# Eight-layer hybrid of causal, linear, retention and softmax attention with feed-forward blocks

A Trainium2 kernel in Tile, and a series of changes to it. Each change is traced through the code, then its result is given.

The kernel keeps four groups of 512 tokens resident in SBUF as `x[g]` and runs eight layers over each group, every layer a Python generator that yields between stages. The driver loop keeps at most two groups in `active` and advances each by one `next` per pass, so the code of two groups is interleaved; `HEADS_NEXT` and `TAIL` hold the younger group back in the head layers. TensorE does the projections, scores and transposes into PSUM tiles of tags `two`, `one` and `held`; ScalarE and VectorE drain them, and with GpSimd combine the results in tagged SBUF tiles. `retention` and `softmax_attention` spread their sixteen heads over 32-row blocks of `spreads[g % 2]` by DMA, and softmax puts the negative row maximum beside the queries in row 8 so that `weights` subtracts it inside the matmul. Tracked accesses generate all semaphores, following the order in which the code is written.

## The kernel

This version passes the check below.

~~~python
from contextlib import ExitStack
import numpy as np
import concourse.bass as bass
import concourse.tile as tile
from concourse import mybir
from concourse.masks import make_identity
from concourse._compat import with_exitstack
F32 = mybir.dt.float32
I32 = mybir.dt.int32
AF = mybir.ActivationFunctionType
ALU = mybir.AluOpType
AX = mybir.AxisListType
P = 128
B, S, D = 8, 256, 128
GROUPS = 4
NT = 4
N = NT * P
HEADS = 16
KDIM = 8
VDIM = 16
VONE = VDIM + 1
ONES = 16
EPS = 1e-5
MASKED = -1e30
PAIRS = [(b, h2) for b in range(2) for h2 in range(HEADS // 2)]
HEADS_NEXT = "heads"
TAIL = "tail"
@with_exitstack
def hybrid(ctx: ExitStack, tc: tile.TileContext, t: dict, out: bass.AP):
    nc = tc.nc
    const = ctx.enter_context(tc.tile_pool(name="const", bufs=1))
    work = ctx.enter_context(tc.tile_pool(name="work", bufs=2))
    work3 = ctx.enter_context(tc.tile_pool(name="work3", bufs=3))
    small = ctx.enter_context(tc.tile_pool(name="small", bufs=4))
    psum = ctx.enter_context(tc.tile_pool(name="psum", bufs=2, space=bass.MemoryType.PSUM))
    def two_banks():
        return psum.tile([P, 2, N], F32, tag="two", name="ps_two")
    def one_bank():
        return psum.tile([P, N], F32, tag="one", name="ps_one", bufs=3)
    def held_bank():
        return psum.tile([P, N], F32, tag="held", name="ps_held", bufs=1)
    def load(name, shape, src=None, dtype=F32):
        tl = const.tile(shape, dtype, tag=name, name=f"c_{name}")
        nc.sync.dma_start(tl, t[name] if src is None else src)
        return tl
    def load_row(name, n):
        tl = const.tile([P, n], F32, tag=name, name=f"c_{name}")
        nc.scalar.dma_start(tl, t[name].partition_broadcast(P))
        return tl
    x = []
    x_in = t["x"].rearrange("(g t p) d -> g p t d", p=P, t=NT)
    x_out = out.rearrange("b s d -> (b s) d").rearrange("(g t p) d -> g p t d", p=P, t=NT)
    for g in range(GROUPS):
        x.append(const.tile([P, NT, D], F32, tag=f"x{g}", name=f"x{g}"))
    nc.sync.dma_start(x[0], x_in[0])
    w_qkv1 = load("a_qkv1", [P, 3, 64])
    for g in range(1, GROUPS):
        nc.sync.dma_start(x[g], x_in[g])
    w_v2 = load("a_v2", [64, D])
    w1 = load("f_w1", [P, 512])
    w2 = load("f_w2", [P, 4, D], t["f_w2"].rearrange("(c p) d -> p c d", p=P))
    w_tpg = load("b_tpg", [P, 192])
    w_ret_qk = load("r_qk", [P, 4, P])
    rot_tab = load("r_tab", [P, 4, S])
    w_ret_vg = load("r_vg", [P, 512])
    w_ret_o = load("r_o", [P, 2, D], t["r_o"].rearrange("(c p) d -> p c d", p=P))
    wi_gate = load("g_gate", [P, 384], dtype=I32)
    wi_up = load("g_up", [P, 384], dtype=I32)
    wi_down = load("g_down", [P, 3, D], t["g_down"].rearrange("(c p) d -> p c d", p=P), dtype=I32)
    w_lora = load("l_w", [P, 3, P])
    lora_a = load("l_a", [8, 3, P])
    lora_b = load("l_b", [8, 3, P])
    w_lora_o = load("l_o", [P, D])
    b1 = const.tile([P, 4], F32, tag="f_b1", name="c_f_b1")
    nc.scalar.dma_start(b1, t["f_b1"])
    b2 = load_row("f_b2", D)
    gamma = load_row("f_gamma", D)
    beta = load_row("f_beta", D)
    b_ret_qk = const.tile([P, 4], F32, tag="r_qkb", name="c_r_qkb")
    nc.scalar.dma_start(b_ret_qk, t["r_qkb"])
    b_ret_vg = load_row("r_vgb", 512)
    b_ret_o = load_row("r_ob", D)
    b_lora_o = load_row("l_ob", D)
    ident = const.tile([P, P], F32, tag="ident", name="ident")
    make_identity(nc, ident)
    minus_half = const.tile([P, 32], F32, tag="mhalf", name="mhalf")
    nc.gpsimd.memset(minus_half, -0.5)
    causal_add = const.tile([P, 3, P], F32, tag="causal_add", name="causal_add")
    nc.gpsimd.memset(causal_add, 0.0)
    causal_mul = const.tile([P, 1, P], F32, tag="causal_mul", name="causal_mul")
    nc.gpsimd.memset(causal_mul, 1.0)
    for c in (0, 2):
        nc.gpsimd.affine_select(
            out=causal_add[:, c, :], in_=causal_add[:, c, :], compare_op=ALU.is_ge,
            fill=MASKED, base=0, pattern=[[-1, P]], channel_multiplier=1,
        )
    nc.gpsimd.affine_select(
        out=causal_mul[:, 0, :], in_=causal_mul[:, 0, :], compare_op=ALU.is_ge,
        fill=0.0, base=0, pattern=[[1, P]], channel_multiplier=-1,
    )
    chunk_mul = const.tile([P, 64], F32, tag="chunk_mul", name="chunk_mul")
    for e in range(2):
        half = slice(64 * e, 64 * e + 64)
        nc.gpsimd.tensor_copy(chunk_mul[half, :], causal_mul[half, 0, half])
    causal_add = causal_add.rearrange("p a b -> p (a b)")
    own_head = const.tile([P, HEADS, VONE], F32, tag="own_head", name="own_head")
    nc.gpsimd.memset(own_head, 1.0)
    for step, base in ((-KDIM, 0), (KDIM, KDIM - 1)):
        nc.gpsimd.affine_select(
            out=own_head, in_=own_head, compare_op=ALU.is_ge, fill=0.0, base=base,
            pattern=[[step, HEADS], [0, VONE]], channel_multiplier=1 if base == 0 else -1,
        )
    values32 = []
    for g in range(2):
        values32.append(const.tile([P, NT, HEADS, 32], F32, tag=f"v{g}", name=f"values32_{g}"))
        nc.gpsimd.memset(values32[g], 1.0)
    spreads = []
    for g in range(2):
        spreads.append(const.tile([P, 4, 2, N], F32, tag=f"spread{g}", name=f"spread{g}"))
        nc.gpsimd.memset(spreads[g][:, :, 0, :], 0.0)
        nc.gpsimd.memset(spreads[g][:, :, 1, :], 1.0)
    def dequantised(wi):
        w = wi.bitcast(F32)
        nc.vector.tensor_copy(w, wi)
        nc.vector.tensor_scalar_mul(w, w, float(np.float32(1.0 / 127.0)))
        return w
    def prepare_ffn_int():
        return (
            dequantised(wi_gate),
            dequantised(wi_up),
            dequantised(wi_down),
        )
    def prepare_lora():
        w = w_lora
        ps = one_bank()
        for i in range(3):
            nc.tensor.matmul(
                ps[:, i * P : (i + 1) * P], lora_a[:, i, :], lora_b[:, i, :], start=True, stop=True
            )
        nc.vector.scalar_tensor_tensor(
            w.rearrange("p i d -> p (i d)"), ps[:, : 3 * P], 2.0,
            w_lora.rearrange("p i d -> p (i d)"), ALU.mult, ALU.add,
        )
        nc.vector.tensor_scalar_mul(w[:, 0, :], w[:, 0, :], float(KDIM**-0.5))
        return w
    def centre_values():
        for w in (w_ret_vg, b_ret_vg):
            v = w[:, : HEADS * VDIM].rearrange("p (h d) -> p h d", h=HEADS)
            mean = const.tile([P, HEADS], F32, tag="r_mean", name="r_mean")
            nc.vector.tensor_reduce(mean, v, AX.X, ALU.add)
            nc.vector.scalar_tensor_tensor(
                v, spread_over(mean, VDIM), -1.0 / VDIM, v, ALU.mult, ALU.add
            )
    def flat(tl):
        return tl.rearrange("p a b -> p (a b)")
    def tokens(row, n):
        return row.unsqueeze(1).to_broadcast([P, n, row.shape[1]])
    def layernorm(src):
        stats = small.tile([P, NT, 6], F32, tag="ln_stats", name="ln_stats")
        mv = small.tile([P, NT, 2], F32, tag="ln_mv", name="ln_mv")
        rstd = small.tile([P, NT], F32, tag="ln_rstd", name="ln_rstd")
        y = work3.tile([P, NT, D], F32, tag="ln_y", name="ln_y")
        for i in range(NT):
            nc.vector.bn_stats(stats[:, i, :], src[:, i, :])
            nc.vector.bn_aggr(mv[:, i, :], stats[:, i, :])
        inverse_root(rstd, mv[:, :, 1], 1.0)
        yield
        for i in range(NT):
            nc.vector.tensor_scalar(
                y[:, i, :], src[:, i, :], mv[:, i, 0:1], rstd[:, i : i + 1], ALU.subtract, ALU.mult
            )
        return y
    def inverse_root(rstd, var, scale):
        nc.vector.tensor_scalar(rstd, var, scale, EPS, ALU.mult, ALU.add)
        nc.gpsimd.tensor_tensor(rstd, rstd, minus_half[:, : rstd.shape[1]], ALU.pow)
    def newton_root(r, a):
        t = small.tile(list(a.shape), F32, tag="root_t", name="root_t")
        nc.vector.tensor_scalar(
            t.bitcast(I32), a.bitcast(I32), 1, None, ALU.logical_shift_right
        )
        nc.vector.tensor_scalar(
            r.bitcast(I32), t.bitcast(I32), -1.0, float(0x5F3759DF), ALU.mult, ALU.add
        )
        for _ in range(3):
            nc.vector.tensor_tensor(t, r, r, ALU.mult)
            nc.vector.scalar_tensor_tensor(t, t, -0.5, a, ALU.mult, ALU.mult)
            nc.vector.scalar_tensor_tensor(r, t, 1.5, r, ALU.add, ALU.mult)
    def transposed(y):
        ps = one_bank()
        for i in range(NT):
            nc.tensor.transpose(ps[:, i * P : (i + 1) * P], y[:, i, :], ident)
        yT = work3.tile([P, N], F32, tag="yT", name="yT")
        nc.scalar.copy(yT, ps)
        yield
        return yT
    def normalised(g):
        y = yield from layernorm(x[g])
        return (yield from transposed(y))
    def add_row_to(g, row):
        nc.gpsimd.tensor_tensor(x[g], x[g], tokens(row, NT), ALU.add)
    def add_to(g, tiles, ps):
        xs = flat(x[g][:, tiles, :])
        nc.vector.tensor_tensor(xs, ps, xs, ALU.add)
    def causal_attention(g):
        yT = yield from normalised(g)
        qk = work.tile([64, 2, N], F32, tag="a_qk", name="a_qk")
        v1T = work.tile([64, N], F32, tag="a_v1T", name="a_v1T")
        ps = two_banks()
        for i in range(2):
            nc.tensor.matmul(ps[:64, i, :], w_qkv1[:, i, :], yT, start=True, stop=True)
        nc.vector.tensor_copy(qk, ps[:64])
        ps = one_bank()
        nc.tensor.matmul(ps[:64, :], w_qkv1[:, 2, :], yT, start=True, stop=True)
        nc.scalar.copy(v1T, ps[:64, :])
        yield
        values = work.tile([P, NT, D], F32, tag="values", name="a_values")
        ps = one_bank()
        for i in range(NT):
            nc.tensor.matmul(
                ps[:, i * P : (i + 1) * P], v1T[:, i * P : (i + 1) * P], w_v2, start=True, stop=True
            )
        nc.scalar.copy(flat(values), ps)
        yield
        for b in range(2):
            at = b * S
            blocks = ((0, 0, P), (P, P, 3 * P))
            ps = one_bank()
            for q0, lo, hi in blocks:
                nc.tensor.matmul(
                    ps[:, lo:hi], qk[:, 0, at + q0 : at + q0 + P], qk[:, 1, at : at + hi - lo],
                    start=True, stop=True,
                )
            s = work.tile([P, 3 * P], F32, tag="rows0", name="a_s")
            nc.vector.scalar_tensor_tensor(s, ps[:, : 3 * P], 0.125, causal_add, ALU.mult, ALU.add)
            nmax = small.tile([P, 2], F32, tag="a_nmax", name="a_nmax")
            sums = small.tile([P, 2], F32, tag="a_sums", name="a_sums")
            p = work.tile([P, 3 * P], F32, tag="rows1", name="a_p")
            for i, (q0, lo, hi) in enumerate(blocks):
                nc.vector.tensor_reduce(nmax[:, i : i + 1], s[:, lo:hi], AX.X, ALU.max, negate=True)
                nc.scalar.activation(
                    p[:, lo:hi], s[:, lo:hi], AF.Exp, bias=nmax[:, i : i + 1],
                    accum_out=sums[:, i : i + 1],
                )
            nc.vector.reciprocal(sums, sums)
            yield
            ps = held_bank()
            for i in range(3):
                nc.tensor.transpose(ps[:, i * P : (i + 1) * P], p[:, i * P : (i + 1) * P], ident)
            pT = work.tile([P, 3 * P], F32, tag="rows2", name="a_pT")
            nc.scalar.copy(pT, ps[:, : 3 * P])
            yield
            ps = one_bank()
            nc.tensor.matmul(ps[:, :P], pT[:, :P], values[:, 2 * b, :], start=True, stop=True)
            nc.tensor.matmul(
                ps[:, P:S], pT[:, P : 2 * P], values[:, 2 * b, :], start=True, stop=False
            )
            nc.tensor.matmul(
                ps[:, P:S], pT[:, 2 * P :], values[:, 2 * b + 1, :], start=False, stop=True
            )
            for i in range(2):
                xs = x[g][:, 2 * b + i, :]
                nc.vector.scalar_tensor_tensor(
                    xs, ps[:, i * P : (i + 1) * P], sums[:, i : i + 1], xs, ALU.mult, ALU.add
                )
    def linear_attention(g):
        yT = yield from normalised(g)
        thetaT = work.tile([32, N], F32, tag="b_thetaT", name="b_thetaT")
        ps = one_bank()
        nc.tensor.matmul(ps[:32, :], w_tpg[:, :32], yT, start=True, stop=True)
        nc.scalar.mul(thetaT, ps[:32, :], float(D**-0.5))
        pg = work.tile([P, NT, 160], F32, tag="rows3", name="b_pg")
        ps = two_banks()
        for i in range(NT):
            nc.tensor.matmul(
                ps[:, i // 2, (i % 2) * 160 : (i % 2) * 160 + 160], yT[:, i * P : (i + 1) * P],
                w_tpg[:, 32:], start=True, stop=True,
            )
        nc.vector.tensor_copy(pg.rearrange("p (a b) f -> p a (b f)", a=2), ps[:, :, :320])
        yield
        m = work.tile([32, 2, D], F32, tag="b_m", name="b_m")
        ps = one_bank()
        for b in range(2):
            for i in range(2):
                nc.tensor.matmul(
                    ps[:32, b * D : (b + 1) * D], pg[:, 2 * b + i, :32], pg[:, 2 * b + i, 32:],
                    start=(i == 0), stop=(i == 1),
                )
        nc.scalar.copy(flat(m), ps[:32, : 2 * D])
        yield
        ps = one_bank()
        for i in range(NT):
            nc.tensor.matmul(
                ps[:, i * D : (i + 1) * D], thetaT[:, i * P : (i + 1) * P], m[:, i // 2, :],
                start=True, stop=True,
            )
        add_to(g, slice(0, NT), ps)
    def ffn_relu(g):
        y = yield from layernorm(x[g])
        yT = yield from transposed(y)
        hT = work.tile([P, 4, N], F32, tag="hT", name="f_hT")
        for c2 in range(2):
            ps = two_banks()
            for k in range(2):
                c = 2 * c2 + k
                nc.tensor.matmul(ps[:, k, :], w1[:, c * P : (c + 1) * P], yT, start=True, stop=True)
            nc.scalar.activation(
                hT[:, 2 * c2, :], ps[:, 0, :], AF.Relu, bias=b1[:, 2 * c2 : 2 * c2 + 1]
            )
            nc.vector.tensor_scalar(
                hT[:, 2 * c2 + 1, :], ps[:, 1, :], b1[:, 2 * c2 + 1 : 2 * c2 + 2], 0.0,
                ALU.add, ALU.max,
            )
        nc.gpsimd.tensor_tensor(y, y, tokens(b2, NT), ALU.add)
        add_row_to(g, beta)
        yield
        ps = one_bank()
        for i in range(NT):
            for c in range(4):
                nc.tensor.matmul(
                    ps[:, i * D : (i + 1) * D], hT[:, c, i * P : (i + 1) * P], w2[:, c, :],
                    start=(c == 0), stop=(c == 3),
                )
        z = work.tile([P, NT, D], F32, tag="rows3", name="f_z")
        nc.vector.tensor_tensor(flat(z), ps, flat(y), ALU.add)
        yield
        zn = yield from layernorm(z)
        nc.gpsimd.tensor_tensor(zn, zn, tokens(gamma, NT), ALU.mult)
        nc.vector.tensor_tensor(flat(x[g]), flat(x[g]), flat(zn), ALU.add)
    def spread_heads(qk, g):
        spread = spreads[g % 2]
        for h in range(HEADS):
            i, j = h % 4, h // 4
            nc.sync.dma_start(
                spread[32 * i : 32 * i + KDIM, j, :, :], qk[KDIM * h : KDIM * (h + 1), :, :]
            )
        return spread
    def by_query(o):
        oT = work.tile([P, 2 * S], F32, tag="rows0", name="h_oT")
        nc.vector.tensor_copy(oT, o)
        ps = one_bank()
        for m in range(2):
            for j in range(2):
                nc.tensor.transpose(
                    ps[:, (2 * m + j) * P : (2 * m + j + 1) * P],
                    oT[:, j * S + m * P : j * S + (m + 1) * P], ident,
                )
        return ps.rearrange("p (h c) -> p h c", c=32)
    def of_heads(y, half):
        return y.rearrange("p (m h) d -> p m h d", m=2)[:, :, 8 * half : 8 * half + 8, :]
    def spread_over(a, n):
        return a.unsqueeze(2).to_broadcast([P, a.shape[1], n])
    def retention(g):
        yT = yield from normalised(g)
        add_row_to(g, b_ret_o)
        qk = work.tile([P, 2, N], F32, tag="qk", name="qk")
        for i in range(2):
            ps = two_banks()
            part = []
            for k in range(2):
                n = 2 * i + k
                nc.tensor.matmul(ps[:, k, :], w_ret_qk[:, n, :], yT, start=True, stop=True)
                r = work.tile([P, N], F32, tag=f"rows{k}", name=f"r_rot{k}")
                nc.vector.scalar_tensor_tensor(
                    r.rearrange("p (b s) -> p b s", b=2),
                    ps[:, k, :].rearrange("p (b s) -> p b s", b=2), b_ret_qk[:, n : n + 1],
                    tokens(rot_tab[:, n, :], 2), ALU.add, ALU.mult,
                )
                part.append(r)
            nc.gpsimd.tensor_tensor(qk[:, i, :], part[0], part[1], ALU.add)
        heads = spread_heads(qk, g)
        v = values32[g % 2]
        gate = work.tile([P, NT, 256], F32, tag="r_gate", name="r_gate")
        for i in range(NT):
            ps = one_bank()
            nc.tensor.matmul(ps, yT[:, i * P : (i + 1) * P], w_ret_vg, start=True, stop=True)
            nc.vector.tensor_tensor(
                v[:, i, :, :VDIM], ps[:, :256].rearrange("p (h d) -> p h d", h=HEADS),
                b_ret_vg[:, :256].rearrange("p (h d) -> p h d", h=HEADS), ALU.add,
            )
            nc.vector.tensor_tensor(gate[:, i, :], ps[:, 256:], b_ret_vg[:, 256:], ALU.add)
        nc.scalar.activation(flat(gate), flat(gate), AF.Silu)
        yield HEADS_NEXT
        def scores(b):
            s = work.tile([P, 4, 8, 64], F32, tag="hT", name="r_s")
            for i2 in range(2):
                ps = two_banks()
                for jt in range(8):
                    for e in range(2):
                        for k in range(2):
                            rows = slice(32 * (2 * i2 + k), 32 * (2 * i2 + k) + KDIM)
                            at = b * S + (jt % 2) * P + 64 * e
                            nc.tensor.matmul(
                                ps[64 * e : 64 * e + 64, k, 64 * jt : 64 * jt + 64],
                                heads[rows, jt // 2, 1, at : at + 64],
                                heads[rows, jt // 2, 0, at : at + 64], start=True, stop=True,
                            )
                nc.vector.tensor_tensor(
                    s[:, 2 * i2 : 2 * i2 + 2, :, :].rearrange("p i n q -> p (i n) q"),
                    ps.rearrange("p k (n q) -> p (k n) q", q=64), tokens(chunk_mul, 16), ALU.mult,
                )
            return s
        def states(b):
            ps = one_bank()
            for m in range(2):
                at = b * S + m * P
                nc.tensor.transpose(ps[:, m * P : (m + 1) * P], qk[:, 1, at : at + P], ident)
            k = work.tile([P, 2, P], F32, tag="l_y", name="r_k")
            nc.scalar.copy(flat(k), ps[:, : 2 * P])
            yield
            state = work.tile([P, 3, HEADS, VONE], F32, tag="r_state", name="r_state")
            for n, pieces in enumerate((((0, 64),), ((0, P),), ((0, P), (1, 64)))):
                ps = one_bank()
                for c, (m, rows) in enumerate(pieces):
                    nc.tensor.matmul(
                        ps[:, : HEADS * VONE], k[:rows, m, :], v[:rows, 2 * b + m, :, :VONE],
                        start=(c == 0), stop=(c == len(pieces) - 1),
                    )
                nc.vector.tensor_tensor(
                    state[:, n, :, :], ps[:, : HEADS * VONE].rearrange("p (h d) -> p h d", h=HEADS),
                    own_head, ALU.mult,
                )
            return state
        def weighted(b, s, state):
            o = work3.tile([P, 4, HEADS, VONE], F32, tag="probs", name="r_o", bufs=4)
            o, sq = o[:, :2, :, :], o[:, 2:, :, :]
            for m in range(2):
                ps = held_bank()
                for e in range(2):
                    if m + e > 0:
                        at = b * S + m * P + 64 * e
                        nc.tensor.matmul(
                            ps[64 * e : 64 * e + 64, : HEADS * VONE], qk[:, 0, at : at + 64],
                            state[:, 2 * m + e - 1, :, :], start=True, stop=False,
                        )
                for h in range(HEADS):
                    for e in range(2):
                        half = slice(64 * e, 64 * e + 64)
                        alone = m + e == 0
                        nc.tensor.matmul(
                            ps[half, VONE * h : VONE * (h + 1)], s[half, h % 4, h // 4 * 2 + m, :],
                            v[half, 2 * b + m, h, :VONE], start=alone,
                            stop=alone or h == HEADS - 1,
                        )
                of = ps[:, : HEADS * VONE]
                nc.scalar.copy(o[:, m, :, :].rearrange("p h d -> p (h d)"), of)
                nc.scalar.activation(
                    sq[:, m, :, :].rearrange("p h d -> p (h d)"), of, AF.Square
                )
            return o, sq
        def finished(b, o, sq):
            o, sq = (a.rearrange("p m h d -> p (m h) d") for a in (o, sq))
            stat = small.tile([P, 3, 2 * HEADS], F32, tag="r_stat", name="r_stat")
            den, var, root = (stat[:, n, :] for n in range(3))
            nc.vector.tensor_scalar(
                den, sq[:, :, VDIM], 1.0, float(VDIM * EPS), ALU.max, ALU.mult
            )
            nc.vector.tensor_reduce(var, sq[:, :, :VDIM], AX.X, ALU.add)
            nc.vector.tensor_tensor(var, var, den, ALU.add)
            newton_root(root, var)
            y = work.tile([P, 2 * HEADS, VDIM], F32, tag="rows2", name="r_y")
            nc.vector.scalar_tensor_tensor(
                y, o[:, :, :VDIM], float(VDIM**0.5), spread_over(root, VDIM), ALU.mult, ALU.mult
            )
            nc.gpsimd.tensor_tensor(flat(y), flat(y), flat(gate[:, 2 * b : 2 * b + 2, :]), ALU.mult)
            yield
            ps = one_bank()
            yf = flat(y)
            for c in range(2):
                for m in range(2):
                    nc.tensor.transpose(
                        ps[:, c * S + m * P : c * S + (m + 1) * P],
                        yf[:, m * 256 + c * P : m * 256 + (c + 1) * P], ident,
                    )
            oT = work.tile([P, 2, S], F32, tag="oT", name="r_oT")
            nc.scalar.copy(flat(oT), ps)
            yield
            ps = one_bank()
            for m in range(2):
                for c in range(2):
                    nc.tensor.matmul(
                        ps[:, m * D : (m + 1) * D], oT[:, c, m * P : (m + 1) * P], w_ret_o[:, c, :],
                        start=(c == 0), stop=(c == 1),
                    )
            add_to(g, slice(2 * b, 2 * b + 2), ps[:, : 2 * D])
        def sequence(b):
            s = scores(b)
            yield
            state = yield from states(b)
            yield
            o, sq = weighted(b, s, state)
            yield
            yield from finished(b, o, sq)
        first, second = sequence(0), sequence(1)
        next(first)
        yield
        next(first)
        going = [first, second]
        while going:
            yield
            going = [part for part in going if next(part, going) is not going]
    def ffn_silu(g, w_gate, w_up, w_down):
        yT = yield from normalised(g)
        hT = work.tile([P, 3, N], F32, tag="hT", name="g_hT")
        for c in range(3):
            ps = two_banks()
            cols = slice(c * P, (c + 1) * P)
            nc.tensor.matmul(ps[:, 0, :], w_gate[:, cols], yT, start=True, stop=True)
            nc.tensor.matmul(ps[:, 1, :], w_up[:, cols], yT, start=True, stop=True)
            nc.scalar.activation(hT[:, c, :], ps[:, 0, :], AF.Silu)
            nc.vector.tensor_tensor(hT[:, c, :], ps[:, 1, :], hT[:, c, :], ALU.mult)
            if c > 0:
                yield
        ps = one_bank()
        for i in range(NT):
            for c in range(3):
                nc.tensor.matmul(
                    ps[:, i * D : (i + 1) * D], hT[:, c, i * P : (i + 1) * P], w_down[:, c, :],
                    start=(c == 0), stop=(c == 2),
                )
        add_to(g, slice(0, NT), ps)
    def softmax_attention(g, w):
        yT = yield from normalised(g)
        add_row_to(g, b_lora_o)
        qk = work.tile([P, 2, N], F32, tag="qk", name="qk")
        ps = two_banks()
        for i in range(2):
            nc.tensor.matmul(ps[:, i, :], w[:, i, :], yT, start=True, stop=True)
        nc.scalar.copy(flat(qk), flat(ps))
        qk = spread_heads(qk, g)
        v = values32[g % 2]
        ps = one_bank()
        for i in range(NT):
            nc.tensor.matmul(
                ps[:, i * D : (i + 1) * D], yT[:, i * P : (i + 1) * P], w[:, 2, :],
                start=True, stop=True,
            )
        nc.scalar.copy(
            v[:, :, :, :KDIM].rearrange("p t h d -> p (t h) d"),
            ps.rearrange("p (n d) -> p n d", d=KDIM),
        )
        yield HEADS_NEXT
        def place(h):
            return slice(32 * (h % 4), 32 * (h % 4) + KDIM), h // 4
        def scores(b, h2):
            ps = two_banks()
            for m in range(2):
                for k in range(2):
                    rows, j = place(2 * h2 + k)
                    nc.tensor.matmul(
                        ps[:, k, m * S : (m + 1) * S],
                        qk[rows, j, 0, b * S + m * P : b * S + (m + 1) * P],
                        qk[rows, j, 1, b * S : (b + 1) * S], start=True, stop=True,
                    )
                yield
            h = 2 * h2 % 8
            nc.vector.tensor_reduce(
                nmax[b, h2 // 4][:, :, h : h + 2].rearrange("p m h -> p h m"),
                ps.rearrange("p k (m s) -> p k m s", m=2), AX.X, ALU.max, negate=True,
            )
        def beside_queries(b, half):
            ps = one_bank()
            nc.tensor.transpose(ps[:16, :P], flat(nmax.pop((b, half))), ident)
            rows = small.tile([16, P], F32, tag="l_rows", name="l_rows")
            nc.vector.tensor_copy(rows, ps[:16, :P])
            for m in range(2):
                for j in range(2):
                    nc.sync.dma_start(
                        qk[KDIM : P : 32, 2 * half + j, 0, b * S + m * P : b * S + (m + 1) * P],
                        rows[8 * m + 4 * j : 8 * m + 4 * j + 4, :],
                    )
        def weights(b, h2):
            ps = [one_bank() for _ in range(2)]
            for c in range(2):
                for k in range(2):
                    rows, j = place(2 * h2 + k)
                    rows = slice(rows.start, rows.start + 32)
                    nc.tensor.matmul(
                        ps[k][:, c * S : (c + 1) * S],
                        qk[rows, j, 1, b * S + c * P : b * S + (c + 1) * P],
                        qk[rows, j, 0, b * S : (b + 1) * S], start=True, stop=True,
                    )
                yield
            p = work3.tile([P, 2, N], F32, tag="probs", name="l_p", bufs=4)
            for k in range(2):
                nc.scalar.activation(p[:, k, :], ps[k], AF.Exp)
            return p
        def weighted(b, pairs, o):
            for c in range(2):
                for k in range(2):
                    for h2, p in pairs:
                        h = 2 * h2 + k
                        i, j = h % 4, h // 4
                        nc.tensor.matmul(
                            o[32 * i : 32 * (i + 1), (j % 2) * S : (j % 2 + 1) * S],
                            v[:, 2 * b + c, h, :], p[:, k, c * S : (c + 1) * S],
                            start=(c == 0), stop=(c == 1),
                        )
        def divided(o, y, half):
            ps = by_query(o)
            rsum = small.tile([P, 16], F32, tag="l_rsum", name="l_rsum")
            nc.vector.reciprocal(rsum, ps[:, :, ONES])
            nc.vector.tensor_tensor(
                of_heads(y, half), ps[:, :, :KDIM].rearrange("p (m h) d -> p m h d", m=2),
                spread_over(rsum, KDIM).rearrange("p (m h) d -> p m h d", m=2), ALU.mult,
            )
        def finished(b, y):
            ps = one_bank()
            yf = flat(y)
            for m in range(2):
                nc.tensor.transpose(ps[:, m * P : (m + 1) * P], yf[:, m * D : (m + 1) * D], ident)
            oT = work.tile([P, S], F32, tag="oT", name="l_oT")
            nc.scalar.copy(oT, ps[:, :S])
            yield
            ps = one_bank()
            for m in range(2):
                nc.tensor.matmul(
                    ps[:, m * D : (m + 1) * D], oT[:, m * P : (m + 1) * P], w_lora_o,
                    start=True, stop=True,
                )
            add_to(g, slice(2 * b, 2 * b + 2), ps[:, : 2 * D])
        LAG = 6
        nmax, made, ends = {}, [], []
        for n in range(len(PAIRS) + LAG + 2):
            first, second = None, None
            if n < len(PAIRS):
                b, h2 = PAIRS[n]
                if h2 % 4 == 0:
                    nmax[b, h2 // 4] = small.tile([P, 2, 8], F32, tag="l_nmax", name="l_nmax")
                first = scores(b, h2)
            if 0 <= n - LAG < len(PAIRS):
                second = weights(*PAIRS[(n - LAG) ^ 1])
            p = None
            for _ in range(3):
                for steps in (first, second):
                    try:
                        if steps is not None:
                            next(steps)
                    except StopIteration as stop:
                        p = stop.value if steps is second else p
            if n < len(PAIRS) and h2 % 4 == 3:
                beside_queries(b, h2 // 4)
            if len(made) == 2:
                b, h2 = PAIRS[n - LAG - 2]
                if h2 == 0:
                    y = work.tile([P, 2 * HEADS, KDIM], F32, tag="l_y", name="l_y")
                if h2 % 4 == 0:
                    o = held_bank()
                weighted(b, made, o)
                if h2 % 4 == 2:
                    divided(o, y, h2 // 4)
                if h2 == 6:
                    ends.append(finished(b, y))
                made = []
            if p is not None:
                made.append((PAIRS[(n - LAG) ^ 1][1], p))
            for end in ends:
                next(end, None)
            yield TAIL if n >= len(PAIRS) - 1 else None
        yield from ends[-1]
    def last(g, *w):
        yield from ffn_silu(g, *w)
        nc.sync.dma_start(x_out[g], x[g])
    def parts():
        for layer in (causal_attention, ffn_relu, linear_attention, ffn_relu):
            for g in range(GROUPS):
                yield g, layer(g)
        w_ffn = prepare_ffn_int()
        w_eff = prepare_lora()
        centre_values()
        for g in range(GROUPS):
            yield g, retention(g)
        for g in range(GROUPS):
            yield g, ffn_silu(g, *w_ffn)
        for g in range(GROUPS):
            yield g, softmax_attention(g, w_eff)
        for g in range(GROUPS):
            yield g, last(g, *w_ffn)
    todo = parts()
    upcoming = next(todo, None)
    active = {}
    while upcoming or active:
        while upcoming and len(active) < 2 and upcoming[0] not in active:
            active[upcoming[0]] = (upcoming[1], None)
            upcoming = next(todo, None)
        for g, (part, said) in list(active.items()):
            oldest = next(iter(active))
            if said == HEADS_NEXT and g != oldest and active[oldest][1] != TAIL:
                continue
            try:
                active[g] = (part, next(part))
            except StopIteration:
                del active[g]
def _retention_tables():
    idx = np.arange(S, dtype=np.float32)
    half = (1.0 / np.power(10000.0, np.linspace(0.0, 1.0, KDIM // 2))).astype(np.float32)
    angle = (idx[None, :] * np.repeat(half, 2)[:, None]).astype(np.float64)
    sign = np.where(np.arange(KDIM) % 2 == 0, -1.0, 1.0)[:, None]
    cos, sin = np.cos(angle), np.sin(angle) * sign
    m = np.arange(S, dtype=np.float64)
    tab = np.empty((HEADS, KDIM, 4, S))
    for h in range(HEADS):
        log_decay = np.log1p(-(2.0 ** (-5.0 - h)))
        norm = np.sqrt(np.cumsum(np.exp(m * log_decay)))
        of_q = np.exp(m * log_decay) / norm
        of_k = np.exp(-m * log_decay) * KDIM**-0.5
        for n, (f, r) in enumerate(((of_q, cos), (of_q, sin), (of_k, cos), (of_k, sin))):
            tab[h, :, n, :] = f[None, :] * r
    return tab.reshape(P, 4, S).astype(np.float32)
def _layout(i):
    def swapped(a):
        return a.reshape(*a.shape[:-1], -1, 2)[..., ::-1].reshape(a.shape)
    q, qb, k, kb = (i[f"L1_attn_a_{n}"] for n in ("q_w", "q_b", "k_w", "k_b"))
    lora = "qkv"
    return {
        "x": i["L0_attn_a_x"].reshape(B * S, D),
        "a_qkv1": np.stack([i[f"L0_attn_a_{n}"] for n in ("w_q", "w_k", "w_v1")], 1),
        "a_v2": i["L0_attn_a_w_v2"],
        "f_w1": i["L0_ffn_w1"][0],
        "f_w2": i["L0_ffn_w2"][0],
        "f_b1": i["L0_ffn_b1"][0].reshape(4, P).T,
        "f_b2": i["L0_ffn_b2"][0],
        "f_gamma": i["L0_ffn_gamma"],
        "f_beta": i["L0_ffn_beta"],
        "b_tpg": np.concatenate([i[f"L0_attn_b_W_{n}"] for n in ("theta", "phi", "g")], 0).T,
        "r_qk": np.stack([q, swapped(q), k, swapped(k)], 1),
        "r_qkb": np.stack([qb, swapped(qb), kb, swapped(kb)], 1),
        "r_tab": _retention_tables(),
        "r_vg": np.concatenate([i["L1_attn_a_v_w"], i["L1_attn_a_g_w"]], 1),
        "r_vgb": np.concatenate([i["L1_attn_a_v_b"], i["L1_attn_a_g_b"]]),
        "r_o": i["L1_attn_a_o_w"],
        "r_ob": i["L1_attn_a_o_b"],
        "g_gate": i["L1_ffn_w_gate"].T,
        "g_up": i["L1_ffn_w_up"].T,
        "g_down": i["L1_ffn_w_down"].T,
        "l_w": np.stack([i[f"L1_attn_b_W{n}"].T for n in lora], 1),
        "l_a": np.stack([i[f"L1_attn_b_A{n}"].T for n in lora], 1),
        "l_b": np.stack([i[f"L1_attn_b_B{n}"] for n in lora], 1),
        "l_o": i["L1_attn_b_Wo"].T,
        "l_ob": i["L1_attn_b_bo"],
    }
def kernel(**inputs):
    import concourse.bacc as bacc
    from concourse.bass_utils import run_bass_kernel_spmd
    nc = bacc.Bacc("TRN2", target_bir_lowering=False, num_devices=1)
    arrays, t = {}, {}
    for name, a in _layout({k: np.asarray(v) for k, v in inputs.items()}).items():
        a = np.ascontiguousarray(a)
        arrays[f"in_{name}"] = a
        t[name] = nc.dram_tensor(
            f"in_{name}", a.shape, mybir.dt.from_np(a.dtype), kind="ExternalInput"
        ).ap()
    out = nc.dram_tensor("out", (B, S, D), F32, kind="ExternalOutput").ap()
    with tile.TileContext(nc) as tc:
        hybrid(tc, t, out)
    return run_bass_kernel_spmd(nc, [arrays], core_ids=[0]).results[0]["out"]
~~~

## The check

Each version is built for the chip and then run in the instruction-level simulator with its race detector on. The run must end, and the outputs must be finite and agree with the reference within bounds. A version can fail by a data race (a PSUM bank conflict among them), a semaphore race, a deadlock, NaN or inf, wrong values, a read of memory that it has not written, or a refusal by the build. The simulator fills memory that was never written with NaN and refuses most reads of bytes that still belong to an earlier tile. Tile gives a tile its slot at its first write; tiles of one tag take their slots in the order in which the code first writes them, while other ready work may be reordered; a deadlock over slots is found when the kernel is built.

## Change 1, to the kernel above

~~~diff
--- before.py
+++ after.py
@@ -387,7 +387,7 @@
                 for jt in range(8):
                     for e in range(2):
                         for k in range(2):
-                            rows = slice(32 * (2 * i2 + k), 32 * (2 * i2 + k) + KDIM)
+                            rows = slice(32 * (2 * i2 + k), 32 * (2 * i2 + k) + 32)
                             at = b * S + (jt % 2) * P + 64 * e
                             nc.tensor.matmul(
                                 ps[64 * e : 64 * e + 64, k, 64 * jt : 64 * jt + 64],
@@ -539,8 +539,9 @@
             ps.rearrange("p (n d) -> p n d", d=KDIM),
         )
         yield HEADS_NEXT
+        nc.sync.dma_start(qk[KDIM:P:32, :, 0, :], qk[KDIM + 1 : P : 32, :, 0, :])
         def place(h):
-            return slice(32 * (h % 4), 32 * (h % 4) + KDIM), h // 4
+            return slice(32 * (h % 4), 32 * (h % 4) + 32), h // 4
         def scores(b, h2):
             ps = two_banks()
             for m in range(2):
@@ -573,7 +574,6 @@
             for c in range(2):
                 for k in range(2):
                     rows, j = place(2 * h2 + k)
-                    rows = slice(rows.start, rows.start + 32)
                     nc.tensor.matmul(
                         ps[k][:, c * S : (c + 1) * S],
                         qk[rows, j, 1, b * S + c * P : b * S + (c + 1) * P],
~~~

The contraction in both `scores` functions widens from `KDIM` to 32 rows per head, and `softmax_attention` gains a DMA that copies row `KDIM + 1` over row `KDIM` in slot 0 of `qk`. Two things are to be checked: whether rows 8 to 31 of each head's slot 0 in `heads` are zero for `retention`, and whether row `KDIM` is zero at every read by softmax `scores`.

Slot 0 of `spreads[g]` is memset to 0.0 and slot 1 to 1.0. `spread_heads` writes rows 0 to 7 of each 32-row block, and `beside_queries` writes row 8 of slot 0. `parts()` yields four `retention` parts, four `ffn_silu` parts, then softmax, and `upcoming[0] not in active` admits a group's `ffn_silu` only once its `retention` has ended. Every retention read of `heads` thus stands before the first `beside_queries`. Rows 8 to 31 are zero, and the 24 added products are 0 times 1.

In softmax two groups share each spread. The DMA copies rows 9, 41, 73 and 105, still zero, over rows 8, 40, 72 and 104 for all `j` and all columns. It precedes the group's first `scores`, and the tracked write holds those matmuls behind it. `beside_queries(b, half)` writes `j` of `2 * half` and `2 * half + 1` in batch `b`'s columns, after the four `scores` of that half have run their three steps. The remaining `scores` read another `j` or the other batch. Row 8 is zero at each read, and `nmax` keeps its value.

Verdict: it passes the check.

Result: the version passed the check.

## Change 2, to the kernel above

~~~diff
--- before.py
+++ after.py
@@ -23,7 +23,6 @@
 EPS = 1e-5
 MASKED = -1e30
 PAIRS = [(b, h2) for b in range(2) for h2 in range(HEADS // 2)]
-HEADS_NEXT = "heads"
 TAIL = "tail"
 @with_exitstack
 def hybrid(ctx: ExitStack, tc: tile.TileContext, t: dict, out: bass.AP):
@@ -203,8 +202,8 @@
         nc.vector.tensor_tensor(xs, ps, xs, ALU.add)
     def causal_attention(g):
         yT = yield from normalised(g)
-        qk = work.tile([64, 2, N], F32, tag="a_qk", name="a_qk")
-        v1T = work.tile([64, N], F32, tag="a_v1T", name="a_v1T")
+        qk = work.tile([64, 2, N], F32, tag="qk", name="a_qk")
+        v1T = work.tile([64, N], F32, tag="b_thetaT", name="a_v1T")
         ps = two_banks()
         for i in range(2):
             nc.tensor.matmul(ps[:64, i, :], w_qkv1[:, i, :], yT, start=True, stop=True)
@@ -297,7 +296,7 @@
     def ffn_relu(g):
         y = yield from layernorm(x[g])
         yT = yield from transposed(y)
-        hT = work.tile([P, 4, N], F32, tag="hT", name="f_hT")
+        hT = work.tile([P, 4, N], F32, tag="hT", bufs=3, name="f_hT")
         for c2 in range(2):
             ps = two_banks()
             for k in range(2):
@@ -326,8 +325,7 @@
         zn = yield from layernorm(z)
         nc.gpsimd.tensor_tensor(zn, zn, tokens(gamma, NT), ALU.mult)
         nc.vector.tensor_tensor(flat(x[g]), flat(x[g]), flat(zn), ALU.add)
-    def spread_heads(qk, g):
-        spread = spreads[g % 2]
+    def spread_heads(qk, spread):
         for h in range(HEADS):
             i, j = h % 4, h // 4
             nc.sync.dma_start(
@@ -367,9 +365,9 @@
                 )
                 part.append(r)
             nc.gpsimd.tensor_tensor(qk[:, i, :], part[0], part[1], ALU.add)
-        heads = spread_heads(qk, g)
-        v = values32[g % 2]
-        gate = work.tile([P, NT, 256], F32, tag="r_gate", name="r_gate")
+        heads = spread_heads(qk, spreads[0])
+        v = values32[0]
+        gate = work.tile([P, NT, 256], F32, tag="r_gate", bufs=1, name="r_gate")
         for i in range(NT):
             ps = one_bank()
             nc.tensor.matmul(ps, yT[:, i * P : (i + 1) * P], w_ret_vg, start=True, stop=True)
@@ -379,9 +377,9 @@
             )
             nc.vector.tensor_tensor(gate[:, i, :], ps[:, 256:], b_ret_vg[:, 256:], ALU.add)
         nc.scalar.activation(flat(gate), flat(gate), AF.Silu)
-        yield HEADS_NEXT
+        yield
         def scores(b):
-            s = work.tile([P, 4, 8, 64], F32, tag="hT", name="r_s")
+            s = work.tile([P, 4, 8, 64], F32, tag="hT", bufs=3, name="r_s")
             for i2 in range(2):
                 ps = two_banks()
                 for jt in range(8):
@@ -496,11 +494,11 @@
         next(first)
         going = [first, second]
         while going:
-            yield
+            yield TAIL if len(going) == 1 else None
             going = [part for part in going if next(part, going) is not going]
     def ffn_silu(g, w_gate, w_up, w_down):
         yT = yield from normalised(g)
-        hT = work.tile([P, 3, N], F32, tag="hT", name="g_hT")
+        hT = work.tile([P, 3, N], F32, tag="hT", bufs=3, name="g_hT")
         for c in range(3):
             ps = two_banks()
             cols = slice(c * P, (c + 1) * P)
@@ -526,8 +524,8 @@
         for i in range(2):
             nc.tensor.matmul(ps[:, i, :], w[:, i, :], yT, start=True, stop=True)
         nc.scalar.copy(flat(qk), flat(ps))
-        qk = spread_heads(qk, g)
-        v = values32[g % 2]
+        qk = spread_heads(qk, spreads[1])
+        v = values32[1]
         ps = one_bank()
         for i in range(NT):
             nc.tensor.matmul(
@@ -538,7 +536,7 @@
             v[:, :, :, :KDIM].rearrange("p t h d -> p (t h) d"),
             ps.rearrange("p (n d) -> p n d", d=KDIM),
         )
-        yield HEADS_NEXT
+        yield
         def place(h):
             return slice(32 * (h % 4), 32 * (h % 4) + KDIM), h // 4
         def scores(b, h2):
@@ -660,36 +658,47 @@
     def last(g, *w):
         yield from ffn_silu(g, *w)
         nc.sync.dma_start(x_out[g], x[g])
-    def parts():
-        for layer in (causal_attention, ffn_relu, linear_attention, ffn_relu):
-            for g in range(GROUPS):
-                yield g, layer(g)
-        w_ffn = prepare_ffn_int()
-        w_eff = prepare_lora()
-        centre_values()
-        for g in range(GROUPS):
-            yield g, retention(g)
-        for g in range(GROUPS):
-            yield g, ffn_silu(g, *w_ffn)
-        for g in range(GROUPS):
-            yield g, softmax_attention(g, w_eff)
-        for g in range(GROUPS):
-            yield g, last(g, *w_ffn)
-    todo = parts()
-    upcoming = next(todo, None)
-    active = {}
-    while upcoming or active:
-        while upcoming and len(active) < 2 and upcoming[0] not in active:
-            active[upcoming[0]] = (upcoming[1], None)
-            upcoming = next(todo, None)
-        for g, (part, said) in list(active.items()):
-            oldest = next(iter(active))
-            if said == HEADS_NEXT and g != oldest and active[oldest][1] != TAIL:
+    made = {}
+    def prepare(g):
+        if g == 0:
+            centre_values()
+            made["ffn"] = prepare_ffn_int()
+            made["lora"] = prepare_lora()
+        yield from linear_attention(g)
+    layers = (
+        (causal_attention, 8.0, 12),
+        (ffn_relu, 8.0, 5),
+        (prepare, 4.0, 5),
+        (ffn_relu, 8.0, 5),
+        (retention, 20.0, 14),
+        (lambda g: ffn_silu(g, *made["ffn"]), 9.0, 5),
+        (lambda g: softmax_attention(g, made["lora"]), 28.0, 28),
+        (lambda g: last(g, *made["ffn"]), 9.0, 5),
+    )
+    LAG = 14.0
+    at = [LAG * g for g in range(GROUPS)]
+    where = [-1] * GROUPS
+    steps, said = [None] * GROUPS, [None] * GROUPS
+    while any(n < len(layers) for n in where):
+        for g in sorted(range(GROUPS), key=lambda g: at[g]):
+            if where[g] == len(layers):
                 continue
+            if steps[g] is None:
+                n = where[g] + 1
+                among_heads = n in (4, 6)
+                if n == len(layers):
+                    where[g] = n
+                    continue
+                if among_heads and any(where[o] == n and said[o] != TAIL for o in range(g)):
+                    at[g] = max(at[g], max(at[o] for o in range(g) if where[o] == n)) + 0.1
+                    continue
+                where[g], steps[g], said[g] = n, layers[n][0](g), None
             try:
-                active[g] = (part, next(part))
+                said[g] = next(steps[g])
             except StopIteration:
-                del active[g]
+                steps[g], said[g] = None, TAIL
+            at[g] += layers[where[g]][1] / layers[where[g]][2]
+            break
 def _retention_tables():
     idx = np.arange(S, dtype=np.float32)
     half = (1.0 / np.power(10000.0, np.linspace(0.0, 1.0, KDIM // 2))).astype(np.float32)
~~~

The two-group loop becomes a clock-driven loop over four groups, `retention` and `softmax_attention` each get one fixed spread and value buffer, and several work tags are shared or resized. Two things are to be checked: whether each group's `retention` is past its reads of `spreads[0]`, `values32[0]` and `gate` at `TAIL`, and whether each group's `softmax_attention` is past its reads of `spreads[1]` and `values32[1]` at `TAIL`.

`next(first)` runs twice before `going` is built, and a `sequence` takes seven `next` calls. `first` ends in the fifth pass, when `second` has had five: `scores` read `heads` on the first, `states` read `v` on the third, `weighted` read `v` on the fourth, `finished` used `gate` on the fifth. At `TAIL` the retention buffers have no reads left.

Softmax says `TAIL` at `n` = 15. `weights` serves `PAIRS[(n - LAG) ^ 1]` with `LAG = 6`, so it reads `spreads[1]` up to `n` = 21, and `weighted` reads `v` up to `n` = 22. The waiting group's clock is 0.1 above the earlier group's clock before that step, and both pay 1.0 a step. Its first three `next` calls follow `n` = 15, 16 and 17, and the third runs `spread_heads(qk, spreads[1])`.

At `n` = 18 to 21 the earlier group therefore multiplies the new group's queries and keys, while row 8 still holds its own negative maximum. The argument of `AF.Exp` is no longer bounded by zero, and the exponential of that `one_bank` overflows to inf.

Verdict: it produces NaN or inf.

Result: the version produced NaN or inf.

~~~text
NonfiniteError: dt.float32@ps_one_3433_set:[[512, 128], [1, 512]]_acted has 253 nonfinite elements, 0.38604736328125%
~~~

## Change 3, to the kernel above

~~~diff
--- before.py
+++ after.py
@@ -23,8 +23,6 @@
 EPS = 1e-5
 MASKED = -1e30
 PAIRS = [(b, h2) for b in range(2) for h2 in range(HEADS // 2)]
-HEADS_NEXT = "heads"
-TAIL = "tail"
 @with_exitstack
 def hybrid(ctx: ExitStack, tc: tile.TileContext, t: dict, out: bass.AP):
     nc = tc.nc
@@ -203,8 +201,8 @@
         nc.vector.tensor_tensor(xs, ps, xs, ALU.add)
     def causal_attention(g):
         yT = yield from normalised(g)
-        qk = work.tile([64, 2, N], F32, tag="a_qk", name="a_qk")
-        v1T = work.tile([64, N], F32, tag="a_v1T", name="a_v1T")
+        qk = work.tile([64, 2, N], F32, tag="qk", name="a_qk")
+        v1T = work.tile([64, N], F32, tag="b_thetaT", name="a_v1T")
         ps = two_banks()
         for i in range(2):
             nc.tensor.matmul(ps[:64, i, :], w_qkv1[:, i, :], yT, start=True, stop=True)
@@ -297,7 +295,7 @@
     def ffn_relu(g):
         y = yield from layernorm(x[g])
         yT = yield from transposed(y)
-        hT = work.tile([P, 4, N], F32, tag="hT", name="f_hT")
+        hT = work.tile([P, 4, N], F32, tag="hT", bufs=3, name="f_hT")
         for c2 in range(2):
             ps = two_banks()
             for k in range(2):
@@ -326,8 +324,7 @@
         zn = yield from layernorm(z)
         nc.gpsimd.tensor_tensor(zn, zn, tokens(gamma, NT), ALU.mult)
         nc.vector.tensor_tensor(flat(x[g]), flat(x[g]), flat(zn), ALU.add)
-    def spread_heads(qk, g):
-        spread = spreads[g % 2]
+    def spread_heads(qk, spread):
         for h in range(HEADS):
             i, j = h % 4, h // 4
             nc.sync.dma_start(
@@ -367,9 +364,9 @@
                 )
                 part.append(r)
             nc.gpsimd.tensor_tensor(qk[:, i, :], part[0], part[1], ALU.add)
-        heads = spread_heads(qk, g)
-        v = values32[g % 2]
-        gate = work.tile([P, NT, 256], F32, tag="r_gate", name="r_gate")
+        heads = spread_heads(qk, spreads[0])
+        v = values32[0]
+        gate = work.tile([P, NT, 256], F32, tag="r_gate", bufs=1, name="r_gate")
         for i in range(NT):
             ps = one_bank()
             nc.tensor.matmul(ps, yT[:, i * P : (i + 1) * P], w_ret_vg, start=True, stop=True)
@@ -379,9 +376,9 @@
             )
             nc.vector.tensor_tensor(gate[:, i, :], ps[:, 256:], b_ret_vg[:, 256:], ALU.add)
         nc.scalar.activation(flat(gate), flat(gate), AF.Silu)
-        yield HEADS_NEXT
+        yield
         def scores(b):
-            s = work.tile([P, 4, 8, 64], F32, tag="hT", name="r_s")
+            s = work.tile([P, 4, 8, 64], F32, tag="hT", bufs=3, name="r_s")
             for i2 in range(2):
                 ps = two_banks()
                 for jt in range(8):
@@ -500,7 +497,7 @@
             going = [part for part in going if next(part, going) is not going]
     def ffn_silu(g, w_gate, w_up, w_down):
         yT = yield from normalised(g)
-        hT = work.tile([P, 3, N], F32, tag="hT", name="g_hT")
+        hT = work.tile([P, 3, N], F32, tag="hT", bufs=3, name="g_hT")
         for c in range(3):
             ps = two_banks()
             cols = slice(c * P, (c + 1) * P)
@@ -526,8 +523,8 @@
         for i in range(2):
             nc.tensor.matmul(ps[:, i, :], w[:, i, :], yT, start=True, stop=True)
         nc.scalar.copy(flat(qk), flat(ps))
-        qk = spread_heads(qk, g)
-        v = values32[g % 2]
+        qk = spread_heads(qk, spreads[1])
+        v = values32[1]
         ps = one_bank()
         for i in range(NT):
             nc.tensor.matmul(
@@ -538,7 +535,7 @@
             v[:, :, :, :KDIM].rearrange("p t h d -> p (t h) d"),
             ps.rearrange("p (n d) -> p n d", d=KDIM),
         )
-        yield HEADS_NEXT
+        yield
         def place(h):
             return slice(32 * (h % 4), 32 * (h % 4) + KDIM), h // 4
         def scores(b, h2):
@@ -655,41 +652,52 @@
                 made.append((PAIRS[(n - LAG) ^ 1][1], p))
             for end in ends:
                 next(end, None)
-            yield TAIL if n >= len(PAIRS) - 1 else None
+            yield
         yield from ends[-1]
     def last(g, *w):
         yield from ffn_silu(g, *w)
         nc.sync.dma_start(x_out[g], x[g])
-    def parts():
-        for layer in (causal_attention, ffn_relu, linear_attention, ffn_relu):
-            for g in range(GROUPS):
-                yield g, layer(g)
-        w_ffn = prepare_ffn_int()
-        w_eff = prepare_lora()
-        centre_values()
-        for g in range(GROUPS):
-            yield g, retention(g)
-        for g in range(GROUPS):
-            yield g, ffn_silu(g, *w_ffn)
-        for g in range(GROUPS):
-            yield g, softmax_attention(g, w_eff)
-        for g in range(GROUPS):
-            yield g, last(g, *w_ffn)
-    todo = parts()
-    upcoming = next(todo, None)
-    active = {}
-    while upcoming or active:
-        while upcoming and len(active) < 2 and upcoming[0] not in active:
-            active[upcoming[0]] = (upcoming[1], None)
-            upcoming = next(todo, None)
-        for g, (part, said) in list(active.items()):
-            oldest = next(iter(active))
-            if said == HEADS_NEXT and g != oldest and active[oldest][1] != TAIL:
+    made = {}
+    def prepare(g):
+        if g == 0:
+            centre_values()
+            made["ffn"] = prepare_ffn_int()
+            made["lora"] = prepare_lora()
+        yield from linear_attention(g)
+    layers = (
+        (causal_attention, 8.0, 12),
+        (ffn_relu, 8.0, 5),
+        (prepare, 4.0, 5),
+        (ffn_relu, 8.0, 5),
+        (retention, 20.0, 14),
+        (lambda g: ffn_silu(g, *made["ffn"]), 9.0, 5),
+        (lambda g: softmax_attention(g, made["lora"]), 28.0, 28),
+        (lambda g: last(g, *made["ffn"]), 9.0, 5),
+    )
+    LAG = 14.0
+    at = [LAG * g for g in range(GROUPS)]
+    where = [-1] * GROUPS
+    steps = [None] * GROUPS
+    while any(n < len(layers) for n in where):
+        for g in sorted(range(GROUPS), key=lambda g: at[g]):
+            if where[g] == len(layers):
                 continue
+            if steps[g] is None:
+                n = where[g] + 1
+                among_heads = n in (4, 6)
+                if n == len(layers):
+                    where[g] = n
+                    continue
+                if among_heads and any(where[o] == n and steps[o] for o in range(g)):
+                    at[g] = max(at[g], max(at[o] for o in range(g) if where[o] == n)) + 0.1
+                    continue
+                where[g], steps[g] = n, layers[n][0](g)
             try:
-                active[g] = (part, next(part))
+                next(steps[g])
             except StopIteration:
-                del active[g]
+                steps[g] = None
+            at[g] += layers[where[g]][1] / layers[where[g]][2]
+            break
 def _retention_tables():
     idx = np.arange(S, dtype=np.float32)
     half = (1.0 / np.power(10000.0, np.linspace(0.0, 1.0, KDIM // 2))).astype(np.float32)
~~~

A clock-driven loop over four groups replaces the two-group loop, `retention` and `softmax_attention` each use one fixed spread and value buffer, and several work tags are shared or resized. Two things are to be checked: whether the `steps[o]` test keeps each group's writes to `spreads` and `values32` after the previous group's last reads, and whether slots of `hT`, `qk` and `r_gate` can be granted in written order.

`steps[o]` turns to `None` only at `StopIteration`, and `where[o] == n and steps[o]` blocks a group while a lower group's generator of layer 4 or 6 lives. On admission every read by that group is already in the code, and tracked accesses order the new writes after it. Retention uses index 0, softmax index 1. When groups 2 and 3 both wait, both hold `at[1] + 0.1`, and the stable sort takes 2 first.

One `retention` at a time needs one `r_gate`. No causal `qk` has reads ahead together with a retention one, so at most two `qk` tiles do: one of those, and a softmax tile used within one step.

The densest `hT` stretch is clocks 49.3 to 52.2: `r_s` of batch 0, `g_hT`, `f_hT` of groups 2 and 3, `r_s` of batch 1. The first three take the three slots. Group 2's `two` banks precede group 3's, and its `w2` bank at 52.4 reads nothing of group 3, so its slot passes to group 3. The first `r_s` leaves through `weighted`, whose `state` banks at 52.2 precede both `w2` banks, and the last tile gets a slot. In tag `held`, group 2's second `weighted` (72.26) is the only one written inside a softmax `o` (group 0, `n` = 12 at 70.34 to `n` = 14 at 72.34); the `p` tiles that close `o` are written at `n` = 12 and 13, before that `r_o`, so `o` closes first.

Verdict: it passes the check.

Result: the version passed the check.

## Change 4, on top of change 3

This one passes the check and is taken as given; some later changes start from it.

~~~diff
--- before.py
+++ after.py
@@ -23,6 +23,7 @@
 EPS = 1e-5
 MASKED = -1e30
 PAIRS = [(b, h2) for b in range(2) for h2 in range(HEADS // 2)]
+TAIL = "tail"
 @with_exitstack
 def hybrid(ctx: ExitStack, tc: tile.TileContext, t: dict, out: bass.AP):
     nc = tc.nc
@@ -493,7 +494,7 @@
         next(first)
         going = [first, second]
         while going:
-            yield
+            yield TAIL if len(going) == 1 else None
             going = [part for part in going if next(part, going) is not going]
     def ffn_silu(g, w_gate, w_up, w_down):
         yT = yield from normalised(g)
@@ -677,7 +678,7 @@
     LAG = 14.0
     at = [LAG * g for g in range(GROUPS)]
     where = [-1] * GROUPS
-    steps = [None] * GROUPS
+    steps, said = [None] * GROUPS, [None] * GROUPS
     while any(n < len(layers) for n in where):
         for g in sorted(range(GROUPS), key=lambda g: at[g]):
             if where[g] == len(layers):
@@ -688,14 +689,14 @@
                 if n == len(layers):
                     where[g] = n
                     continue
-                if among_heads and any(where[o] == n and steps[o] for o in range(g)):
+                if among_heads and any(where[o] == n and said[o] != TAIL for o in range(g)):
                     at[g] = max(at[g], max(at[o] for o in range(g) if where[o] == n)) + 0.1
                     continue
-                where[g], steps[g] = n, layers[n][0](g)
+                where[g], steps[g], said[g] = n, layers[n][0](g), None
             try:
-                next(steps[g])
+                said[g] = next(steps[g])
             except StopIteration:
-                steps[g] = None
+                steps[g], said[g] = None, TAIL
             at[g] += layers[where[g]][1] / layers[where[g]][2]
             break
 def _retention_tables():
~~~

## Change 5, to the kernel above

~~~diff
--- before.py
+++ after.py
@@ -203,8 +203,8 @@
         nc.vector.tensor_tensor(xs, ps, xs, ALU.add)
     def causal_attention(g):
         yT = yield from normalised(g)
-        qk = work.tile([64, 2, N], F32, tag="a_qk", name="a_qk")
-        v1T = work.tile([64, N], F32, tag="a_v1T", name="a_v1T")
+        qk = work.tile([64, 2, N], F32, tag="qk", name="a_qk")
+        v1T = work.tile([64, N], F32, tag="b_thetaT", name="a_v1T")
         ps = two_banks()
         for i in range(2):
             nc.tensor.matmul(ps[:64, i, :], w_qkv1[:, i, :], yT, start=True, stop=True)
~~~

In `causal_attention`, `qk` moves from tag `a_qk` to tag `qk`, and `v1T` moves from tag `a_v1T` to tag `b_thetaT`, so both share slots with tiles of later layers. Two things are to be checked: whether the slots of tag `qk` can be granted in written order across layers, and whether a `b_thetaT` slot holds both the 64-row `v1T` and the 32-row `thetaT`.

`active` holds at most two groups, each with one part. `causal_attention`, `retention` and `softmax_attention` each open one `qk` tile, and all reads of it are in the code before the group leaves `active`. When a part first writes its `qk`, at most one other group has a `qk` with reads still ahead. With two slots, one is either free or held by a tile whose reads all stand earlier in the code. The earliest waiting write therefore always gets its slot, and no circle forms. Both shapes take 2 * 512 * 4 = 4,096 bytes per partition.

`v1T` is `[64, N]` and `thetaT` is `[32, N]`. Each needs 2,048 bytes per partition, and a slot reserves its bytes on all 128 partitions, so either fits. `nc.scalar.copy(v1T, ps[:64, :])` fills all 64 rows before the `w_v2` matmuls, `nc.scalar.mul` fills all 32 rows of `thetaT`, and `nc.vector.tensor_copy(qk, ps[:64])` fills the whole causal `qk`. No byte of an earlier tile is read. Each part opens at most one `b_thetaT` tile, so two groups need at most two slots.

Verdict: it passes the check.

Result: the version passed the check.

## Change 6, to the kernel above

~~~diff
--- before.py
+++ after.py
@@ -539,8 +539,9 @@
             ps.rearrange("p (n d) -> p n d", d=KDIM),
         )
         yield HEADS_NEXT
+        nc.sync.dma_start(qk[KDIM:P:32, :, 0, :], qk[KDIM + 1 : P : 32, :, 0, :])
         def place(h):
-            return slice(32 * (h % 4), 32 * (h % 4) + KDIM), h // 4
+            return slice(32 * (h % 4), 32 * (h % 4) + 32), h // 4
         def scores(b, h2):
             ps = two_banks()
             for m in range(2):
~~~

In `softmax_attention`, `place` now returns 32 rows per head, and after `HEADS_NEXT` a DMA copies row `KDIM + 1` over row `KDIM` in slot 0 of `qk`. Two things are to be checked: whether `scores` reads only zeros in rows 8 to 31 of slot 0, before `beside_queries` writes there, and whether the DMA follows the previous group's last `weights` reads of the same spread.

Slot 0 of a spread is memset to 0.0. `spread_heads` fills rows 0 to 7 of each 32-row block and `beside_queries` fills row 8, so rows 9 to 31 stay zero. The DMA copies row 9 onto row 8 in all four blocks, for `j` 0 to 3 and 512 columns, ahead of `scores`; the tracked write holds those matmuls behind it. Pairs 0 to 3 read `j` 0 and 1 of batch 0, and only then does `beside_queries(0, 0)` write there; pairs 4 to 7 read `j` 2 and 3; batch 1 reads columns 256 to 511. Each `scores` meets zeros against the ones of slot 1.

Groups 0 and 2 share `spreads[0]`. Group 1 stays at `HEADS_NEXT` until group 0 says `TAIL` at `n` = 15; group 0 then has eight trips left and group 1 twenty-four. Group 0 leaves `active` first, and only then does group 2 enter. Its DMA is written after group 0's last `weights` at `n` = 21 and is ordered behind it. Group 2 then waits for group 1's `TAIL`, so group 3 enters after group 1 has left.

Verdict: it passes the check.

Result: the version passed the check.

## Change 7, on top of change 4

~~~diff
--- before.py
+++ after.py
@@ -202,8 +202,8 @@
         nc.vector.tensor_tensor(xs, ps, xs, ALU.add)
     def causal_attention(g):
         yT = yield from normalised(g)
-        qk = work.tile([64, 2, N], F32, tag="qk", name="a_qk")
-        v1T = work.tile([64, N], F32, tag="b_thetaT", name="a_v1T")
+        qk = work.tile([64, 2, N], F32, tag="a_qk", name="a_qk")
+        v1T = work.tile([64, N], F32, tag="a_v1T", name="a_v1T")
         ps = two_banks()
         for i in range(2):
             nc.tensor.matmul(ps[:64, i, :], w_qkv1[:, i, :], yT, start=True, stop=True)
@@ -296,7 +296,7 @@
     def ffn_relu(g):
         y = yield from layernorm(x[g])
         yT = yield from transposed(y)
-        hT = work.tile([P, 4, N], F32, tag="hT", bufs=3, name="f_hT")
+        hT = work.tile([P, 4, N], F32, tag="hT", name="f_hT")
         for c2 in range(2):
             ps = two_banks()
             for k in range(2):
@@ -367,7 +367,7 @@
             nc.gpsimd.tensor_tensor(qk[:, i, :], part[0], part[1], ALU.add)
         heads = spread_heads(qk, spreads[0])
         v = values32[0]
-        gate = work.tile([P, NT, 256], F32, tag="r_gate", bufs=1, name="r_gate")
+        gate = work.tile([P, NT, 256], F32, tag="r_gate", name="r_gate")
         for i in range(NT):
             ps = one_bank()
             nc.tensor.matmul(ps, yT[:, i * P : (i + 1) * P], w_ret_vg, start=True, stop=True)
@@ -379,7 +379,7 @@
         nc.scalar.activation(flat(gate), flat(gate), AF.Silu)
         yield
         def scores(b):
-            s = work.tile([P, 4, 8, 64], F32, tag="hT", bufs=3, name="r_s")
+            s = work.tile([P, 4, 8, 64], F32, tag="hT", name="r_s")
             for i2 in range(2):
                 ps = two_banks()
                 for jt in range(8):
@@ -498,7 +498,7 @@
             going = [part for part in going if next(part, going) is not going]
     def ffn_silu(g, w_gate, w_up, w_down):
         yT = yield from normalised(g)
-        hT = work.tile([P, 3, N], F32, tag="hT", bufs=3, name="g_hT")
+        hT = work.tile([P, 3, N], F32, tag="hT", name="g_hT")
         for c in range(3):
             ps = two_banks()
             cols = slice(c * P, (c + 1) * P)
@@ -653,7 +653,7 @@
                 made.append((PAIRS[(n - LAG) ^ 1][1], p))
             for end in ends:
                 next(end, None)
-            yield
+            yield TAIL if n >= len(PAIRS) - 1 else None
         yield from ends[-1]
     def last(g, *w):
         yield from ffn_silu(g, *w)
~~~

The work tags return to their earlier names and the default buffer count, including two for `hT` and `r_gate`, and `softmax_attention` yields `TAIL` from its last pair of scores on. Two things are to be checked: whether two `hT` slots can be granted in written order with four groups in flight, and whether `spreads[1]` and `values32[1]` have no reads left by the earlier group when the next writes them.

Group 1 enters `retention` at clock 43.2, after group 0's `TAIL`. The `hT` tiles are first written as group 1's `r_s` of batch 0 (47.5), group 0's `g_hT` (49.9), `r_s` of batch 1 (50.3), then `f_hT` of group 2 (50.8) and of group 3 (51.2). The first `r_s` is freed by its `weighted`. `g_hT` and the second `r_s` hold both slots, and group 2's `f_hT` waits.

Its two `two_banks()` tiles wait to be drained into `f_hT`, so both `two` slots are held. Group 3's first such tile is next in order, and the `c` = 2 bank of `g_hT` (51.7) stands behind it; `g_hT` is never completed or released. The second `r_s` is freed by `weighted` (54.6), which needs `state`. The `one` banks of `state` (53.2) stand behind group 2's `one` bank (52.4), whose first matmul reads `f_hT`. The circle is closed.

Softmax's `TAIL` at `n` = 15 also leaves `weights` reading `spreads[1]` up to `n` = 21, past the next `spread_heads`. Only a run meets that fault; the build stops first.

Verdict: it deadlocks.

Result: the version deadlocked.

~~~text
DeadlockException: Deadlock detected!
Tile f_hT_1851 (needed by I-1855, InstActivation from kernel.py::305) is waiting for a slot of tag 'hT' of pool 'work' (bufs=2); all of that tag's slots are held by g_hT_1760, r_s_1782.
Tile ps_two_1865 (needed by I-1866, InstMatmult from kernel.py::304) is waiting for a slot of tag 'two' of pool 'psum' (bufs=2); all of that tag's slots are held by ps_two_1852, ps_two_1857.
If the tiles on a line above must be live at the same time, raise bufs= for their tag or give some of them another tag.
  line 762, in kernel: with tile.TileContext(nc) as tc:
~~~

## Change 8, on top of change 4

~~~diff
--- before.py
+++ after.py
@@ -367,7 +367,7 @@
             nc.gpsimd.tensor_tensor(qk[:, i, :], part[0], part[1], ALU.add)
         heads = spread_heads(qk, spreads[0])
         v = values32[0]
-        gate = work.tile([P, NT, 256], F32, tag="r_gate", bufs=1, name="r_gate")
+        gate = work.tile([P, NT, 256], F32, tag="r_gate", name="r_gate")
         for i in range(NT):
             ps = one_bank()
             nc.tensor.matmul(ps, yT[:, i * P : (i + 1) * P], w_ret_vg, start=True, stop=True)
@@ -379,7 +379,7 @@
         nc.scalar.activation(flat(gate), flat(gate), AF.Silu)
         yield
         def scores(b):
-            s = work.tile([P, 4, 8, 64], F32, tag="hT", bufs=3, name="r_s")
+            s = work.tile([P, 4, 8, 64], F32, tag="hT", name="r_s")
             for i2 in range(2):
                 ps = two_banks()
                 for jt in range(8):
@@ -498,7 +498,7 @@
             going = [part for part in going if next(part, going) is not going]
     def ffn_silu(g, w_gate, w_up, w_down):
         yT = yield from normalised(g)
-        hT = work.tile([P, 3, N], F32, tag="hT", bufs=3, name="g_hT")
+        hT = work.tile([P, 3, N], F32, tag="hT", name="g_hT")
         for c in range(3):
             ps = two_banks()
             cols = slice(c * P, (c + 1) * P)
@@ -653,7 +653,7 @@
                 made.append((PAIRS[(n - LAG) ^ 1][1], p))
             for end in ends:
                 next(end, None)
-            yield
+            yield TAIL if n >= len(PAIRS) - 1 else None
         yield from ends[-1]
     def last(g, *w):
         yield from ffn_silu(g, *w)
~~~

`r_gate` and the `hT` tiles of `retention` and `ffn_silu` return to the default buffer count, `f_hT` keeps `bufs=3`, and `softmax_attention` yields `TAIL` from its last pair of scores on. Two things are to be checked: whether `weights` and `weighted` of one group precede the next group's writes to `spreads[1]` and `values32[1]`, and whether the pool accepts the `bufs` values given for tag `hT`.

`softmax_attention` says `TAIL` from `n` = 15. `weights` then still reads `spreads[1]` up to `n` = 21, and `weighted` reads `values32[1]` up to `n` = 22. The next group, 0.1 behind on a clock of 1.0 a step, runs its third `next` after `n` = 17. That call holds `spread_heads(qk, spreads[1])` and the copy into `v`, so four `weights` calls of the earlier group would read the new group's rows. That is a fault of values, and only a built kernel in the simulator can show it.

`f_hT` keeps `bufs=3`, and group 0's first `ffn_relu` opens tag `hT` with three slots. `r_s` and `g_hT` now name no count and take two from `work`. Tiles of one tag share its slots, so the tag has one count. Group 0's `retention` reaches `next(first)` on its fourth `next`, and `scores` asks for `tag="hT"` with two. That `tile` call is refused during tracing, before scheduling and before any instruction runs. `g_hT` repeats the contradiction one layer later; the two `r_gate` slots contradict nothing.

Verdict: the build refuses it.

Result: the version was refused by the build.

~~~text
AssertionError: In a pool, same tags must have the same bufs, align_bytes and offset, but bufs 2 != 3 or align_bytes 32 != 32 or offset None != None for hT
  line 697, in hybrid: said[g] = next(steps[g])
  line 492, in retention: next(first)
  line 484, in sequence: s = scores(b)
  line 382, in scores: s = work.tile([P, 4, 8, 64], F32, tag="hT", name="r_s")
~~~

## Change 9, on top of change 4

~~~diff
--- before.py
+++ after.py
@@ -494,7 +494,7 @@
         next(first)
         going = [first, second]
         while going:
-            yield TAIL if len(going) == 1 else None
+            yield
             going = [part for part in going if next(part, going) is not going]
     def ffn_silu(g, w_gate, w_up, w_down):
         yT = yield from normalised(g)
@@ -653,7 +653,7 @@
                 made.append((PAIRS[(n - LAG) ^ 1][1], p))
             for end in ends:
                 next(end, None)
-            yield
+            yield TAIL if n >= len(PAIRS) - 1 else None
         yield from ends[-1]
     def last(g, *w):
         yield from ffn_silu(g, *w)
~~~

`retention` no longer yields `TAIL` when one sequence remains, while `softmax_attention` yields it from its last pair of scores on. Two things are to be checked: whether `said` becomes `TAIL` for every finished `retention` so that waiting groups proceed, and whether the earlier group's reads of `spreads[1]` and `values32[1]` are all issued before the next group's `softmax_attention` overwrites them.

On `StopIteration` the loop sets `said[g]` to `TAIL`, so a finished `retention` admits the next group. Twelve `next` calls at 20/14 put the four entries at clocks 29.2, 45.0, 60.8 and 76.6.

Softmax says `TAIL` at `n` = 15 while `weights` reads `spreads[1]` up to `n` = 21, past the next group's `spread_heads`. That fault needs a run; the build stops first. Group 0 enters softmax at 55.3, so group 1 enters at 73.4, with `n` = 8 at 84.4 and `n` = 9 at 85.4. Group 3's first retention `weighted` falls between, at 85.2.

At `n` = 8 `o = held_bank()` takes the only `held` slot until `divided` at `n` = 10, which needs the `p` tiles of `n` = 8 and 9. The `p` of `n` = 9 has tag `probs` and is first written after group 3's `r_o`. `r_o` is copied from group 3's `held_bank()`, which waits for `o`. Both `one` banks of `n` = 9 stay full behind that `AF.Exp`; `n` = 10 takes the third, and its second bank finds none. The circle is closed.

Verdict: it deadlocks.

Result: the version deadlocked.

~~~text
DeadlockException: Deadlock detected!
Tile ps_held_3774 (needed by I-3775, InstMatmult from kernel.py::429) is waiting for a slot of tag 'held' of pool 'psum' (bufs=1); all of that tag's slots are held by ps_held_3739.
Tile ps_one_3871 (needed by I-3873, InstMatmult from kernel.py::575) is waiting for a slot of tag 'one' of pool 'psum' (bufs=3); all of that tag's slots are held by ps_one_3855, ps_one_3856, ps_one_3870.
If the tiles on a line above must be live at the same time, raise bufs= for their tag or give some of them another tag.
  line 762, in kernel: with tile.TileContext(nc) as tc:
~~~
